# A change to a kernel

A Trainium2 kernel in Tile for eight cores. Each change is traced through the code before it is run; then its result is given, and at the end why.

## The inputs

From the reference program:

~~~python
kernel_name = 'mk_xattn_ffn_d1_seqx_r4_cd7249'
~~~

The reference program's inputs, by name, type and shape, before any split over the cores:

~~~text
x: bfloat16 [64, 128, 256]
ctx_1024: bfloat16 [64, 128, 256]
L0_xattn_Wq: bfloat16 [256, 256]
L0_xattn_bq: bfloat16 [256]
L0_xattn_Wk: bfloat16 [256, 256]
L0_xattn_bk: bfloat16 [256]
L0_xattn_Wv: bfloat16 [256, 256]
L0_xattn_bv: bfloat16 [256]
L0_xattn_Wo: bfloat16 [256, 256]
L0_xattn_bo: bfloat16 [256]
L0_ffn_kernel_router_DE: bfloat16 [256, 8]
L0_ffn_kernel_gating_EDF: bfloat16 [8, 256, 512]
L0_ffn_kernel_up_EDF: bfloat16 [8, 256, 512]
L0_ffn_kernel_down_EFD: bfloat16 [8, 512, 256]
~~~

## The kernel

This version passes the check below.

~~~python
import concourse.tile as tile
import concourse.bass as bass
from concourse import mybir
from concourse.libnrt import PhysicalAddress, logical_to_physical_core_id, get_dma_mask_from_physical
from concourse.masks import make_identity
BF = mybir.dt.bfloat16
F32 = mybir.dt.float32
I32 = mybir.dt.int32
U32 = mybir.dt.uint32
AF = mybir.ActivationFunctionType
ALU = mybir.AluOpType
AX = mybir.AxisListType
ET = mybir.EngineType
NH = 2
T = 4
TOK = T * 128
NE = 8
ND = (2 * TOK - NE) // 128
NB = NE + ND
WC = 3072
NWD = 5
NC = 2
XW = 129
BIG = 1 << 20
def input_shard_spec():
    s = (("core_a", "core_b", "hbm"), None, None)
    return {"x": s, "ctx_1024": s}
def kernel(tc, ins, outs):
    nc = tc.nc
    out = outs[0]
    ov = out.rearrange("(r b) s d -> s r b d", r=8)
    ovr = out.rearrange("(r b) s d -> r b s d", r=8)
    groups = [list(range(8))]
    with (
        tc.sbuf_pool(name="cst", bufs=1) as cst,
        tc.tile_pool(name="dr", bufs=1, space=bass.MemoryType.DRAM) as dr,
        tc.sbuf_pool(name="wk", bufs=2) as wk,
        tc.psum_pool(name="pss", bufs=4) as pss,
        tc.psum_pool(name="psm", bufs=4) as psm,
    ):
        rcv = [nc.dram_tensor(f"rcv{h}", [8, T // NC, 128, 256], BF, kind="Internal") for h in range(NH * NC)]
        res = [cst.tile([128, T, 256], BF, name=f"res{h}") for h in range(NH)]
        with tc.collective(replica_groups=groups, shared_outs=[r[:] for r in rcv], sems=NH * NC) as cc:
            build(tc, nc, ins, ov, ovr, cst, dr, wk, pss, psm, rcv, res, cc)
def build(tc, nc, ins, ov, ovr, cst, dr, wk, pss, psm, rcv, res, cc):
    V, S, G, P, SP = nc.vector, nc.scalar, nc.gpsimd, nc.tensor, nc.sync
    pid = SP.partition_id()
    S.preload_act_table_set("natural_log_exp_and_others")
    x_sb, c_sb = [], []
    for h in range(NH):
        xt = cst.tile([128, T, 256], BF, name=f"x{h}")
        ct = cst.tile([128, T, 256], BF, name=f"c{h}")
        x_sb.append(xt)
        c_sb.append(ct)
    def load_xc(h):
        SP.dma_start(out=x_sb[h][:], in_=ins["x"][h * T:(h + 1) * T].rearrange("b s d -> s b d"))
        S.dma_start(out=c_sb[h][:], in_=ins["ctx_1024"][h * T:(h + 1) * T].rearrange("b s d -> s b d"))
    load_xc(0)
    Wq = cst.tile([128, 2, 256], BF, name="Wq")
    Wk = cst.tile([128, 2, 256], BF, name="Wk")
    Wv = cst.tile([128, 2, 256], BF, name="Wv")
    WoX = cst.tile([128, 2, 264], BF, name="WoX")
    for t_, n_ in ((Wq, "L0_xattn_Wq"), (Wk, "L0_xattn_Wk"), (Wv, "L0_xattn_Wv")):
        SP.dma_start(out=t_[:], in_=ins[n_].rearrange("(k p) n -> p k n", p=128))
    brow = cst.tile([8, 128], BF, name="brow")
    for i, n_ in enumerate(("bq", "bk", "bo")):
        S.dma_start(out=brow[2 * i:2 * i + 2, :], in_=ins["L0_xattn_" + n_].rearrange("(m p) -> m p", p=128))
    bvb = cst.tile([128, 256], BF, name="bvb")
    bob_ = cst.tile([128, 256], BF, name="bob_")
    S.dma_start(out=bob_[:], in_=ins["L0_xattn_bo"][:].partition_broadcast(128))
    S.dma_start(out=bvb[:], in_=ins["L0_xattn_bv"][:].partition_broadcast(128))
    SP.dma_start(out=WoX[:, :, 0:256], in_=ins["L0_xattn_Wo"].rearrange("(k p) n -> p k n", p=128))
    Wr = cst.tile([128, 2, 8], BF, name="Wr")
    S.dma_start(out=Wr[:], in_=ins["L0_ffn_kernel_router_DE"].rearrange("(k p) n -> p k n", p=128))
    for h in range(1, NH):
        load_xc(h)
    NROW = NE * TOK
    xg_d = [nc.dram_tensor(f"xgd{h}", [NROW, XW], I32, kind="Internal") for h in range(NH)]
    y_d = [nc.dram_tensor(f"yd{h}", [2 * TOK, 256], BF, kind="Internal") for h in range(NH)]
    zt = cst.tile([128, XW], I32, name="zt")
    G.memset(zt[:], 0)
    def zfill(h):
        for q in range(0, NROW, 1024):
            a = min(1024, NROW - q) // 128
            SP.dma_start(out=xg_d[h][q:q + a * 128, :].rearrange("(p a) c -> p a c", a=a), in_=zt[:].unsqueeze(1).to_broadcast([128, a, XW]))
    zfill(0)
    We = cst.tile([128, NE, WC], BF, name="We")
    for e in range(NE):
        for o, n_, k in ((0, "kernel_gating_EDF", 2), (1024, "kernel_up_EDF", 2), (2048, "kernel_down_EFD", 4)):
            SP.dma_start(
                out=We[:, e, o:o + 1024].rearrange("p (k n) -> p k n", k=k),
                in_=ins["L0_ffn_" + n_][e].rearrange("(k p) n -> p k n", p=128),
            )
    zfill(1)
    wp_d = nc.dram_tensor("wpd", [NE, 128, WC], BF, kind="Internal")
    def pack(lo, hi):
        for e in range(lo, hi):
            SP.dma_start(out=wp_d[e], in_=We[:, e, :])
    pack(0, 4)
    ident = cst.tile([128, 128], BF, name="ident")
    make_identity(nc, ident[:])
    ones = cst.tile([128, 128], BF, name="ones")
    V.memset(ones[:], 1.0)
    tri = cst.tile([128, 128], BF, name="tri")
    G.affine_select(out=tri[:], in_=ones[:], pattern=[[1, 128]], compare_op=ALU.is_gt, fill=0.0, base=0, channel_multiplier=-1)
    def iota_f(name, shape, pattern, base, cm):
        ti = cst.tile(shape, I32, name=name + "_i")
        G.iota(ti[:], pattern=pattern, base=base, channel_multiplier=cm)
        tf = cst.tile(shape, F32, name=name)
        conv.append((tf, ti))
        return tf
    mhalf = cst.tile([128, T], F32, name="mhalf")
    G.memset(mhalf[:], -0.5)
    epsc = cst.tile([128, 1], F32, name="epsc")
    V.memset(epsc[:], 1e-5)
    def scatter(key, **kw):
        i = G.indirect_dma_start(**kw)
        tc.declare_no_dep(i.ins, group=key, reason="the index lists of these scatters are disjoint")
        tc.add_to_no_dep_group(key, i.ins)
        return i
    xr, Vaug = [], []
    for h in range(NH):
        t_ = cst.tile([128, T, 2, XW], I32, name=f"xr{h}")
        G.iota(t_[:, :, :, 128], pattern=[[256, T], [1, 2]], base=0, channel_multiplier=2)
        xr.append(t_)
        va = cst.tile([128, T, 16, 17], BF, name=f"va{h}")
        G.memset(va[:, :, :, 16:17], 1.0)
        Vaug.append(va)
    x2L = [cst.tile([128, T, 264], F32, name=f"x2L{h}") for h in range(NH)]
    mv2 = [cst.tile([128, T, 2], F32, name=f"mvb{h}") for h in range(NH)]
    xb = [cst.tile([128, T, 264], F32, name=f"xb{h}") for h in range(NH)]
    rs2 = [cst.tile([128, T], F32, name=f"rsb{h}") for h in range(NH)]
    wts = [cst.tile([128, T, 2], F32, name=f"wts{h}") for h in range(NH)]
    recs = [cst.tile([128, T, 16], F32, name=f"recs{h}") for h in range(NH)]
    QKV = [None] * NH
    Wc = cst.tile([128, 2, 2, 8], BF, name="Wc")
    MLO = cst.tile([128, 2, 8], BF, name="MLO")
    ebr = cst.tile([128, 8], BF, name="ebr")
    V.memset(ebr[:], 0.0)
    Ms = [cst.tile([128, T, 8], BF, name=f"Ms{h}") for h in range(NH)]
    tops = [cst.tile([128, T, 8], F32, name=f"top{h}") for h in range(NH)]
    idxs = [cst.tile([128, T, 2], I32, name=f"idx{h}") for h in range(NH)]
    ohs = [cst.tile([128, T, 2, 8], F32, name=f"oh{h}") for h in range(NH)]
    late = {(NH - 1, t): cst.tile([128, 16, 16], BF, name=f"ob{t}") for t in range(T - 2, T)}
    def setup_late():
        for tf, ti in conv:
            V.tensor_copy(tf[:], ti[:])
        yield
        sp_ = psm.tile([128, 16], F32, name="mm")
        for k in range(2):
            P.matmul(sp_[:, 0:8], lhsT=ones[:], rhs=Wr[:, k, :], start=(k == 0), stop=(k == 1))
        wc = cst.tile([128, 2, 8], F32, name="wc")
        V.scalar_tensor_tensor(out=wc[:], in0=sp_[:, 0:8].unsqueeze(1).to_broadcast([128, 2, 8]), scalar=-1.0 / 256, in1=Wr[:], op0=ALU.mult, op1=ALU.add)
        V.tensor_copy(Wc[:, 0, :, :], wc[:])
        V.tensor_tensor(out=Wc[:, 1, :, :], in0=wc[:], in1=Wc[:, 0, :, :], op=ALU.subtract)
        bob = cst.tile([128, 2, 128], BF, name="bob")
        for k in range(2):
            V.tensor_scalar(out=bob[:, k, :], in0=ones[:], scalar1=bcol[:, 4 + k:5 + k], scalar2=None, op0=ALU.mult)
        yield
        wot = psm.tile([128, 2, 256], BF, name="mm")
        for kd in range(2):
            for m in range(2):
                P.transpose(wot[:, kd, m * 128:(m + 1) * 128], WoX[:, m, kd * 128:(kd + 1) * 128], ident[:])
        WoT = cst.tile([128, 2, 256], BF, name="WoT")
        V.tensor_copy(WoT[:], wot[:])
        sp2 = psm.tile([128, 16], F32, name="mm")
        for i in range(4):
            P.matmul(sp2[:, 0:8], lhsT=bob[:, i % 2, :], rhs=Wc[:, i // 2, i % 2, :], start=(i == 0), stop=(i == 3))
        for h in range(NH):
            V.tensor_copy(xb[h][:, :, 256:264], sp2[:, 0:8].unsqueeze(1).to_broadcast([128, T, 8]))
        yield
        mps = psm.tile([128, 2, 8], F32, name="mm")
        for m in range(2):
            for i in range(4):
                P.matmul(mps[:, m, :], lhsT=WoT[:, i % 2, m * 128:(m + 1) * 128], rhs=Wc[:, i // 2, i % 2, :], start=(i == 0), stop=(i == 3))
        V.tensor_copy(WoX[:, :, 256:264], mps[:])
        V.tensor_tensor(out=MLO[:], in0=mps[:], in1=WoX[:, :, 256:264], op=ALU.subtract)
        V.tensor_copy(ebr[0:1, :], iota8[0:1, 0, :])
        V.tensor_scalar(out=ebr[0:1, :], in0=ebr[0:1, :], scalar1=float(TOK), scalar2=None, op0=ALU.mult)
        yield
    def rstd(o, var):
        G.tensor_scalar(out=o, in0=var, scalar1=1e-5, scalar2=None, op0=ALU.add)
        G.tensor_tensor(out=o, in0=o, in1=mhalf[:, 0:o.shape[1]], op=ALU.pow)
    bcol = cst.tile([128, 6], F32, name="bcol")
    modd = cst.tile([128, 1], F32, name="modd")
    meven = cst.tile([128, 1], F32, name="meven")
    pi = cst.tile([128, 1], I32, name="pi")
    G.iota(pi[:], pattern=[[0, 1]], base=0, channel_multiplier=1)
    conv = []
    iota8 = iota_f("iota8", [128, 1, 8], [[0, 1], [1, 8]], 0, 0)
    jrow = iota_f("jrow", [128, ND], [[1, ND]], 0, 0)
    b128 = iota_f("b128", [128, 1, T - 1], [[0, 1], [128, T - 1]], 128, 0)
    pcol = iota_f("pcol", [128, 1], [[0, 1]], 0, 1)
    def masks():
        par = cst.tile([128, 1], I32, name="par")
        V.tensor_scalar(out=par[:], in0=pi[:], scalar1=4, scalar2=1, op0=ALU.logical_shift_right, op1=ALU.bitwise_and)
        V.tensor_copy(modd[:], par[:])
        V.tensor_scalar(out=meven[:], in0=modd[:], scalar1=-1.0, scalar2=1.0, op0=ALU.mult, op1=ALU.add)
    def bias_cols():
        bps = psm.tile([128, 8], BF, name="mm")
        P.transpose(bps[:, 0:6], brow[0:6, :], ident[0:6, 0:6])
        V.tensor_copy(bcol[:], bps[:, 0:6])
    def prep(h):
        st = wk.tile([128, T, 6], F32, name="st")
        mv = wk.tile([128, T, 2], F32, name="mv")
        rs = wk.tile([128, T], F32, name="rs")
        nm = wk.tile([128, T], F32, name="nm")
        xn = wk.tile([128, T, 256], BF, name="xn", bufs=1)
        def tp(src, name, eng):
            ps = psm.tile([128, 2, TOK], BF, name="mm")
            for t in range(T):
                for k in range(2):
                    P.transpose(ps[:, k, t * 128:(t + 1) * 128], src[:, t, k * 128:(k + 1) * 128], ident[:])
            o = wk.tile([128, 2, TOK], BF, name=name)
            if eng is S:
                S.copy(o[:], ps[:])
            else:
                V.tensor_copy(o[:], ps[:])
            return o
        for t in range(T):
            V.bn_stats(out=st[:, t, :], in_=x_sb[h][:, t, :])
        for t in range(T):
            V.bn_aggr(out=mv[:, t, :], in_=st[:, t, :])
        S.activation(rs[:], mv[:, :, 1], AF.Ln, bias=epsc[:])
        S.activation(rs[:], rs[:], AF.Exp, scale=-0.5)
        cT = tp(c_sb[h], "cT", S)
        yield
        if h == 0:
            masks()
        V.scalar_tensor_tensor(out=nm[:], in0=mv[:, :, 0], scalar=-1.0, in1=rs[:], op0=ALU.mult, op1=ALU.mult)
        for t in range(T):
            V.tensor_scalar(out=xn[:, t, :], in0=x_sb[h][:, t, :], scalar1=rs[:, t:t + 1], scalar2=nm[:, t:t + 1], op0=ALU.mult, op1=ALU.add)
        if h == 0:
            bias_cols()
        yield
        KT = wk.tile([128, 2, TOK], BF, name="KT")
        def kproj(m):
            ps = psm.tile([128, TOK], F32, name="mm")
            for k in range(2):
                P.matmul(ps[:], lhsT=Wk[:, k, m * 128:(m + 1) * 128], rhs=cT[:, k, :], start=(k == 0), stop=(k == 1))
            S.activation(KT[:, m, :], ps[:], AF.Identity, bias=bcol[:, 2 + m:3 + m])
        xnT = tp(xn, "xnT", V)
        kproj(0)
        yield
        kproj(1)
        Qm = wk.tile([128, 2, T, 2, 128], BF, name="Qm")
        for m in range(2):
            ps = psm.tile([128, TOK], F32, name="mm")
            for k in range(2):
                P.matmul(ps[:], lhsT=Wq[:, k, m * 128:(m + 1) * 128], rhs=xnT[:, k, :], start=(k == 0), stop=(k == 1))
            qt = wk.tile([128, T, 128], BF, name="qt")
            S.activation(qt[:].rearrange("p t q -> p (t q)"), ps[:], AF.Identity, bias=bcol[:, m:m + 1])
            V.tensor_scalar(out=Qm[:, m, :, 0, :], in0=qt[:], scalar1=meven[:], scalar2=None, op0=ALU.mult)
            (G if h else V).tensor_scalar(out=Qm[:, m, :, 1, :], in0=qt[:], scalar1=modd[:], scalar2=None, op0=ALU.mult)
            if m == 1:
                QKV[h] = [KT, Qm, None]
            yield
        va = Vaug[h]
        for t in range(0, T, 2):
            ps = psm.tile([128, 2, 256], F32, name="mm")
            for u in range(2):
                for k in range(2):
                    P.matmul(ps[:, u, :], lhsT=cT[:, k, (t + u) * 128:(t + u + 1) * 128], rhs=Wv[:, k, :], start=(k == 0), stop=(k == 1))
            for u in range(2):
                V.tensor_tensor(out=va[:, t + u, :, 0:16], in0=ps[:, u, :].rearrange("p (a b) -> p a b", b=16), in1=bvb[:].rearrange("p (a b) -> p a b", b=16), op=ALU.add)
            yield
        for t in range(T):
            G.tensor_tensor(out=xb[h][:, t, 0:256], in0=x_sb[h][:, t, :], in1=bob_[:], op=ALU.add)
        QKV[h][2] = tp(x_sb[h], "xT", S)
        yield
    def scores_fast(h, t, g, E_):
        KT, Qm, xT = QKV[h]
        s_ps = pss.tile([128, 512], F32, name="sc")
        for m in range(2):
            P.matmul(
                s_ps[:, m * 256:(m + 1) * 256], lhsT=KT[32 * g:32 * g + 32, m, t * 128:(t + 1) * 128],
                rhs=Qm[32 * g:32 * g + 32, m, t, :, :], start=True, stop=True, tile_position=(32 * g, 0),
            )
        S.activation(E_[:, g].rearrange("p a b c -> p (a b c)"), s_ps[:], AF.Exp, scale=0.25)
    def scores_max(h, t):
        KT, Qm, xT = QKV[h]
        E_ = wk.tile([128, 4, 2, 2, 128], BF, name="E_")
        for g in range(4):
            s_ps = pss.tile([128, 512], F32, name="sc")
            for m in range(2):
                for pr in range(2):
                    P.matmul(
                        s_ps[:, (2 * m + pr) * 128:(2 * m + pr + 1) * 128], lhsT=Qm[32 * g:32 * g + 32, m, t, pr, :],
                        rhs=KT[32 * g:32 * g + 32, m, t * 128:(t + 1) * 128], start=True, stop=True, tile_position=(32 * g, 0),
                    )
            mx = wk.tile([128, 4], F32, name="mx")
            V.tensor_reduce(out=mx[:], in_=s_ps[:].rearrange("p (a b) -> p a b", b=128), axis=AX.X, op=ALU.max)
            V.tensor_scalar(out=mx[:], in0=mx[:], scalar1=-0.25, scalar2=None, op0=ALU.mult)
            Eq = wk.tile([128, 4, 128], BF, name="Eq")
            for i in range(4):
                S.activation(Eq[:, i, :], s_ps[:, i * 128:(i + 1) * 128], AF.Exp, scale=0.25, bias=mx[:, i:i + 1])
            et = psm.tile([128, 4, 128], BF, name="mm")
            for i in range(4):
                P.transpose(et[:, i, :], Eq[:, i, :], ident[:])
            V.tensor_copy(E_[:, g].rearrange("p a b c -> p (a b c)"), et[:].rearrange("p a b -> p (a b)"))
        return E_
    def newE():
        return wk.tile([128, 4, 2, 2, 128], BF, name="E_")
    r0 = [None]
    def pull():
        if r0[0] is not None:
            run(r0[0], 2)
    def av(h, t, E_):
        va = Vaug[h]
        o_ps = psm.tile([128, 16, 17], F32, name="mm")
        for hd in range(16):
            m, g, pr = hd // 8, (hd % 8) // 2, hd % 2
            P.matmul(o_ps[:, hd, :], lhsT=E_[:, g, m, pr, :], rhs=va[:, t, hd, :], start=True, stop=True)
        rec = recs[h][:, t, :]
        V.reciprocal(rec, o_ps[:, :, 16])
        pull()
        ob = late[h, t] if (h, t) in late else wk.tile([128, 16, 16], BF, name="ob")
        V.tensor_tensor(out=ob[:], in0=o_ps[:, :, 0:16], in1=rec.unsqueeze(2).to_broadcast([128, 16, 16]), op=ALU.mult)
        pull()
        return ob
    def ot(ob):
        ops = psm.tile([128, 2, 128], BF, name="mm")
        for k in range(2):
            P.transpose(ops[:, k, :], ob[:, 8 * k:8 * k + 8, :].rearrange("p a b -> p (a b)"), ident[:])
        oT = wk.tile([128, 2, 128], BF, name="oT")
        S.copy(oT[:], ops[:])
        pull()
        return oT
    def x2(h, t, oT):
        xT = QKV[h][2]
        x2p = psm.tile([128, 264], F32, name="mm")
        for k in range(2):
            P.matmul(x2p[:], lhsT=oT[:, k, :], rhs=WoX[:, k, :], start=(k == 0), stop=False)
        for k in range(2):
            P.matmul(x2p[:, 256:264], lhsT=oT[:, k, :], rhs=MLO[:, k, :], start=False, stop=False)
        for i in range(4):
            P.matmul(x2p[:, 256:264], lhsT=xT[:, i % 2, t * 128:(t + 1) * 128], rhs=Wc[:, i // 2, i % 2, :], start=False, stop=(i == 3))
        V.tensor_tensor(out=x2L[h][:, t, :], in0=x2p[:], in1=xb[h][:, t, :], op=ALU.add)
        pull()
        st2 = wk.tile([128, 6], F32, name="st2")
        V.max(out=tops[h][:, t, :], in_=x2L[h][:, t, 256:264])
        V.bn_stats(out=st2[:], in_=x2L[h][:, t, 0:256])
        pull()
        ix = wk.tile([128, 8], U32, name="ix")
        V.max_index(out=ix[:], in_max=tops[h][:, t, :], in_values=x2L[h][:, t, 256:264])
        V.bn_aggr(out=mv2[h][:, t, :], in_=st2[:])
        pull()
        ixf = wk.tile([128, 2, 1], F32, name="ixf")
        V.tensor_copy(ixf[:, :, 0], ix[:, 0:2])
        return ixf
    def rs_act(h, t):
        S.activation(rs2[h][:, t:t + 1], mv2[h][:, t, 1:2], AF.Ln, bias=epsc[:])
        S.activation(rs2[h][:, t:t + 1], rs2[h][:, t:t + 1], AF.Exp, scale=-0.5)
    def onehot(h, t, ixf):
        V.tensor_tensor(out=ohs[h][:, t], in0=iota8[:].to_broadcast([128, 2, 8]), in1=ixf[:].to_broadcast([128, 2, 8]), op=ALU.is_equal)
    def onesum(h, t):
        V.tensor_tensor(out=Ms[h][:, t, :], in0=ohs[h][:, t, 0, :], in1=ohs[h][:, t, 1, :], op=ALU.add)
    def route(h, t, oT):
        onehot(h, t, x2(h, t, oT))
        onesum(h, t)
    def ranks(h, t):
        rp = psm.tile([128, 8], F32, name="mm")
        P.matmul(rp[:], lhsT=ones[:], rhs=ebr[:], start=True, stop=False)
        for j in range(t):
            P.matmul(rp[:], lhsT=ones[:], rhs=Ms[h][:, j, :], start=False, stop=False)
        P.matmul(rp[:], lhsT=tri[:], rhs=Ms[h][:, t, :], start=False, stop=True)
        return rp
    def slots(h, t):
        rp = ranks(h, t)
        A = wk.tile([128, 2, 8], F32, name="A")
        V.tensor_tensor(out=A[:], in0=ohs[h][:, t], in1=rp[:].unsqueeze(1).to_broadcast([128, 2, 8]), op=ALU.mult)
        pull()
        with nc.allow_low_precision(reason="one nonzero integer term per row"):
            V.tensor_reduce(out=idxs[h][:, t, :], in_=A[:], axis=AX.X, op=ALU.add)
        pull()
    def scat(h, t):
        for k in range(2):
            scatter(
                f"sx{h}", out=xg_d[h][:], out_offset=bass.IndirectOffsetOnAxis(ap=idxs[h][:, t, k:k + 1], axis=0),
                in_=xr[h][:, t, k, :], in_offset=None, bounds_check=NROW - 1, oob_is_err=False,
            )
    def ln2(h, t):
        nm2 = wk.tile([128, 1], F32, name="nm2")
        V.scalar_tensor_tensor(out=nm2[:], in0=mv2[h][:, t, 0:1], scalar=-1.0, in1=rs2[h][:, t:t + 1], op0=ALU.mult, op1=ALU.mult)
        pull()
        xrb = xr[h][:].bitcast(BF)
        V.tensor_scalar(out=xrb[:, t, 0, 0:256], in0=x2L[h][:, t, 0:256], scalar1=rs2[h][:, t:t + 1], scalar2=nm2[:], op0=ALU.mult, op1=ALU.add)
        pull()
        G.tensor_copy(xr[h][:, t, 1, 0:128], xr[h][:, t, 0, 0:128])
    def attention_max(h):
        for t in range(T):
            ob = av(h, t, scores_max(h, t))
            if (h, t) in late:
                continue
            route(h, t, ot(ob))
            rs_act(h, t)
            ln2(h, t)
            slots(h, t)
            if h == 0:
                scat(h, t)
    def run(gen, n=1 << 20):
        for _ in range(n):
            if next(gen, run) is run:
                return
    oks = cst.tile([128, NH], F32, name="oks")
    def guard(h):
        ok = wk.tile([128, T * 16], F32, name="ok")
        rv_ = recs[h][:].rearrange("p t a -> p (t a)")
        V.tensor_scalar(out=ok[:], in0=rv_, scalar1=1e-30, scalar2=None, op0=ALU.is_ge)
        V.scalar_tensor_tensor(out=ok[:], in0=rv_, scalar=1e30, in1=ok[:], op0=ALU.is_le, op1=ALU.mult)
        V.tensor_reduce(out=oks[:, h:h + 1], in_=ok[:], axis=AX.X, op=ALU.add)
    def verdict():
        okb = wk.tile([128, 1], BF, name="okb")
        V.tensor_tensor(out=okb[:], in0=oks[:, 0:1], in1=oks[:, 1:2], op=ALU.add)
        fp = psm.tile([128, 1], F32, name="mm")
        P.matmul(fp[:], lhsT=ones[:], rhs=okb[:], start=True, stop=True)
        bad = cst.tile([128, 1], I32, name="bad")
        V.tensor_scalar(out=bad[:], in0=fp[:], scalar1=128.0 * T * 16 * NH - 0.5, scalar2=None, op0=ALU.is_lt)
        return bad
    def b3(ap, n):
        return ap.unsqueeze(2).to_broadcast([128, T, n])
    blk = [None] * NH
    keep = {}
    def kt(shape, dt, name):
        if name not in keep:
            keep[name] = cst.tile(shape, dt, name=name)
        return keep[name]
    def blocktab(h):
        f = lambda n, sh=(128, T, 8), d=F32: wk.tile(list(sh), d, name=n)
        cp = psm.tile([128, 8], F32, name="mm")
        for t in range(T):
            P.matmul(cp[:], lhsT=ones[:], rhs=Ms[h][:, t, :], start=(t == 0), stop=(t == T - 1))
        n = f("n", (128, 8))
        V.tensor_copy(n[:], cp[:])
        yield
        nb4 = f("nb4", (128, 8, T - 1))
        V.tensor_tensor(out=nb4[:], in0=n[:].unsqueeze(2).to_broadcast([128, 8, T - 1]), in1=b128[:].to_broadcast([128, 8, T - 1]), op=ALU.is_gt)
        yield
        nb = f("nb", (128, 8))
        V.tensor_reduce(out=nb[:], in_=nb4[:], axis=AX.X, op=ALU.add)
        yield
        C = f("C", (128, 1, 8))
        V.tensor_tensor_scan(out=C[:, 0, :], data0=nb[:], data1=nb[:], initial=0.0, op0=ALU.add, op1=ALU.bypass)
        yield
        val = kt([128, NB], I32, f"val{h}")
        V.tensor_scalar(out=val[:, 0:NE], in0=n[:], scalar1=pcol[:], scalar2=None, op0=ALU.is_gt)
        yield
        des = kt([128, NB], I32, f"des{h}")
        G.memset(des[:], BIG)
        sh = (128, ND, 8)
        le = f("le", sh)
        bj = lambda ap: ap.unsqueeze(2).to_broadcast(list(sh))
        V.tensor_tensor(out=le[:], in0=C[:].to_broadcast(list(sh)), in1=bj(jrow[:]), op=ALU.is_le)
        yield
        ej = f("ej", (128, ND))
        V.tensor_reduce(out=ej[:], in_=le[:], axis=AX.X, op=ALU.add)
        yield
        le2 = f("le2", sh)
        V.tensor_tensor(out=le2[:], in0=le[:], in1=nb[:].unsqueeze(1).to_broadcast(list(sh)), op=ALU.mult)
        yield
        cx = f("cx", (128, ND))
        V.tensor_reduce(out=cx[:], in_=le2[:], axis=AX.X, op=ALU.add)
        yield
        bjv = f("bjv", (128, ND))
        V.scalar_tensor_tensor(out=bjv[:], in0=jrow[:], scalar=1.0, in1=cx[:], op0=ALU.add, op1=ALU.subtract)
        yield
        V.tensor_scalar(out=bjv[:], in0=bjv[:], scalar1=128.0, scalar2=None, op0=ALU.mult)
        yield
        tab = kt([128, 3, ND], I32, f"tab{h}")
        V.tensor_copy(tab[:, 2, :], ej[:])
        yield
        V.tensor_scalar(out=tab[:, 1, :], in0=ej[:], scalar1=7.0, scalar2=None, op0=ALU.min)
        yield
        rowf = f("rowf", (128, ND))
        V.scalar_tensor_tensor(out=rowf[:], in0=ej[:], scalar=float(TOK), in1=bjv[:], op0=ALU.mult, op1=ALU.add)
        yield
        V.tensor_scalar(out=tab[:, 0, :], in0=rowf[:], scalar1=float(NROW - 128), scalar2=None, op0=ALU.min)
        yield
        V.tensor_tensor(out=le[:], in0=iota8[:].to_broadcast(list(sh)), in1=bj(ej[:]), op=ALU.is_equal)
        yield
        V.tensor_tensor(out=le[:], in0=le[:], in1=n[:].unsqueeze(1).to_broadcast(list(sh)), op=ALU.mult)
        yield
        nj = f("nj", (128, ND))
        V.tensor_reduce(out=nj[:], in_=le[:], axis=AX.X, op=ALU.add)
        yield
        V.tensor_tensor(out=nj[:], in0=nj[:], in1=bjv[:], op=ALU.subtract)
        yield
        V.tensor_scalar(out=val[:, NE:NB], in0=nj[:], scalar1=pcol[:], scalar2=None, op0=ALU.is_gt)
        yield
        blk[h] = (tab, val, des)
    def weights(h):
        f = lambda n, sh=(128, T, 8), d=F32: wk.tile(list(sh), d, name=n)
        top = tops[h]
        ex, den = f("ex"), f("den")
        V.tensor_tensor(out=ex[:], in0=top[:], in1=b3(top[:, :, 0], 8), op=ALU.subtract)
        V.tensor_tensor(out=ex[:], in0=ex[:], in1=b3(rs2[h][:], 8), op=ALU.mult)
        S.activation(ex[:], ex[:], AF.Tanh, scale=0.5)
        V.tensor_scalar(out=den[:], in0=ex[:], scalar1=-1.0, scalar2=1.0, op0=ALU.mult, op1=ALU.add)
        V.reciprocal(den[:], den[:])
        V.scalar_tensor_tensor(out=ex[:], in0=ex[:], scalar=1.0, in1=den[:], op0=ALU.add, op1=ALU.mult)
        sm = f("sm", (128, T))
        V.tensor_reduce(out=sm[:], in_=ex[:], axis=AX.X, op=ALU.add)
        V.reciprocal(sm[:], sm[:])
        d = f("d", (128, T))
        V.tensor_tensor(out=d[:], in0=ex[:, :, 0], in1=ex[:, :, 1], op=ALU.subtract)
        V.tensor_tensor(out=d[:], in0=d[:], in1=sm[:], op=ALU.mult)
        S.activation(d[:], d[:], AF.Tanh, scale=0.5)
        for k in range(2):
            V.tensor_scalar(out=wts[h][:, :, k], in0=d[:], scalar1=0.5 - k, scalar2=0.5, op0=ALU.mult, op1=ALU.add)
    xsl, wdl = [[], []], [[], []]
    wds = [cst.tile([128, 1, WC], BF, name=f"wd{i}") for i in range(NWD)]
    def fetch_x(h):
        xv = xg_d[h][:].rearrange("(e r) c -> r e c", r=TOK)
        for q in range(0, NE, 4):
            if ("xs", h, q) not in keep:
                keep["xs", h, q] = wk.tile([128, 4, XW], I32, name="xs", bufs=4)
            SP.dma_start(out=keep["xs", h, q][:], in_=xv[0:128, q:q + 4, :])
    def load_x(h):
        for q in range(0, NE, 4):
            xg = keep["xs", h, q]
            for i in range(4):
                xsl[h].append(xg[:, i, :])
    def load_des(h):
        tab, val, des = blk[h]
        for q in range(0, NE, 4):
            V.copy_predicated(des[:, q:q + 4], val[:, q:q + 4], keep["xs", h, q][:, :, 128])
    def load_xg(h, lo=0, hi=ND):
        tab, val, des = blk[h]
        for i in range(lo, hi):
            rr = nc.values_load(tab[0:1, 0, i:i + 1], engines=(ET.SP,), min_val=0, max_val=NROW - 128, skip_runtime_bounds_check_because="clamped to the last block")
            xg = wk.tile([128, XW], I32, name="xg", bufs=NH * ND)
            keep["w", h, i] = xg, wds[(h * ND + i) % NWD]
            SP.dma_start(out=xg[:], in_=xg_d[h][bass.ds(rr, 128), :])
    def load_w(h, lo, hi):
        tab, val, des = blk[h]
        for i in range(lo, hi):
            er = nc.values_load(tab[0:1, 1, i:i + 1], engines=(ET.SP,), min_val=0, max_val=7, skip_runtime_bounds_check_because="clamped to the last expert")
            when, src = {}, We[:, bass.ds(er, 1), :]
            if h or i >= NWD:
                cr = nc.values_load(tab[0:1, 2, i:i + 1], engines=(ET.SP,), min_val=0, max_val=8, skip_runtime_bounds_check_because="number of experts that end before this block")
                src = wp_d[bass.ds(er, 1)].rearrange("e p c -> p e c")
                when = dict(cond=(cr < NE), cond_hint=True)
            SP.dma_start(out=keep["w", h, i][1][:], in_=src, **when)
    def load_d(h, lo, hi):
        tab, val, des = blk[h]
        for i in range(lo, hi):
            xg, wd = keep["w", h, i]
            V.copy_predicated(des[:, NE + i:NE + i + 1], val[:, NE + i:NE + i + 1], xg[:, 128:129])
            xsl[h].append(xg[:])
            wdl[h].append(wd[:, 0, :])
    def trans(xg):
        xb_ = xg.bitcast(BF)
        tp_ = psm.tile([128, 2, 128], BF, name="mm")
        for k in range(2):
            P.transpose(tp_[:, k, :], xb_[:, k * 128:(k + 1) * 128], ident[:])
        xgT = wk.tile([128, 2, 128], BF, name="xgT", bufs=4)
        V.tensor_copy(xgT[:], tp_[:])
        return xgT
    def up_gate(xgT, w):
        gp = pss.tile([128, 512], F32, name="sc")
        up = pss.tile([128, 512], F32, name="sc")
        for ps, o in ((gp, 0), (up, 1024)):
            for m in range(4):
                for k in range(2):
                    P.matmul(ps[:, m * 128:(m + 1) * 128], lhsT=w[:, o + k * 512 + m * 128:o + k * 512 + m * 128 + 128], rhs=xgT[:, k, :], start=(k == 0), stop=(k == 1))
        sl = wk.tile([128, 512], BF, name="sl", bufs=3)
        S.activation(sl[:], gp[:], AF.Silu)
        hT = wk.tile([128, 4, 128], BF, name="hT", bufs=3)
        V.tensor_tensor(out=hT[:].rearrange("p a b -> p (a b)"), in0=up[:], in1=sl[:], op=ALU.mult)
        return hT
    def down(h, j, hT, w):
        yp = psm.tile([128, 256], F32, name="mm")
        for k in range(4):
            P.matmul(yp[:], lhsT=hT[:, k, :], rhs=w[:, 2048 + k * 256:2048 + (k + 1) * 256], start=(k == 0), stop=(k == 3))
        ys = wk.tile([128, 256], BF, name="ys", bufs=8)
        S.copy(ys[:], yp[:])
        scatter(
            f"sy{h}", out=y_d[h][:], out_offset=bass.IndirectOffsetOnAxis(ap=blk[h][2][:, j:j + 1], axis=0),
            in_=ys[:], in_offset=None, bounds_check=2 * TOK - 1, oob_is_err=False,
        )
    def weight(h, j):
        return We[:, j, :] if j < NE else wdl[h][j - NE]
    def moe(jobs, after=None):
        jobs = list(jobs)
        tq = [trans(xsl[h][j]) for h, j in jobs[:2]]
        prev = None
        for i, (h, j) in enumerate(jobs):
            w = weight(h, j)
            cur = (h, j, up_gate(tq.pop(0), w), w)
            if i + 2 < len(jobs):
                h2, j2 = jobs[i + 2]
                tq.append(trans(xsl[h2][j2]))
            if prev is not None:
                down(*prev)
            if after and i - 1 in after:
                after[i - 1]()
            prev = cur
            yield
        down(*prev)
        yield
    def gather_y(h):
        yv = y_d[h][:].rearrange("(t p k) d -> p t (k d)", p=128, k=2)
        yc = wk.tile([128, T, 2, 256], BF, name="yc", bufs=1)
        for c in range(NC):
            t0, t1 = c * T // NC, (c + 1) * T // NC
            SP.dma_start(out=yc[:, t0:t1].rearrange("p t k d -> p t (k d)"), in_=yv[:, t0:t1])
        keep["yc"] = yc
    def combine(h, t):
        yc = keep["yc"]
        tmp = wk.tile([128, 256], F32, name="tmp")
        V.scalar_tensor_tensor(out=tmp[:], in0=yc[:, t, 0, :], scalar=wts[h][:, t, 0:1], in1=x2L[h][:, t, 0:256], op0=ALU.mult, op1=ALU.add)
        V.scalar_tensor_tensor(out=res[h][:, t, :], in0=yc[:, t, 1, :], scalar=wts[h][:, t, 1:2], in1=tmp[:], op0=ALU.mult, op1=ALU.add)
    def send(h, c):
        t0, t1 = c * T // NC, (c + 1) * T // NC
        i = h * NC + c
        for arm in tc.SwitchCoreId([ET.Pool]):
            me = arm.logical % 8
            here = int(arm) % 128
            if me == 0:
                cc.wait_entry_barrier(synchronizes=[rcv[i][:]])
            else:
                dst = logical_to_physical_core_id(arm.logical - me, arm.node_id_4)
                pa = PhysicalAddress.from_phys(dst, node_id=arm.node_id_4)
                cc.remote_dma(rcv[i][me].rearrange("b s d -> s b d"), res[h][:, t0:t1, :], remote_sem=cc.sems[i], pid=pa.pnc, routing_id=pa.rid, dma_engine_mask=get_dma_mask_from_physical(here, dst))
    def own(h, c):
        t0, t1 = c * T // NC, (c + 1) * T // NC
        SP.dma_start(out=ov[:, 0, h * T + t0:h * T + t1, :], in_=res[h][:, t0:t1, :])
    def receive(h):
        for c in range(NC):
            t0, t1 = c * T // NC, (c + 1) * T // NC
            i = h * NC + c
            own(h, c)
            for arm in tc.SwitchCoreId([ET.Pool]):
                here = int(arm) % 128
                if arm.logical % 8 == 0:
                    tot = 0
                    for r in range(1, 8):
                        ph = logical_to_physical_core_id(arm.logical + r, arm.node_id_4)
                        tot += bin(get_dma_mask_from_physical(ph, here)).count("1")
                    cc.wait_inc(cc.sems[i], tot, acquire=[rcv[i][:]])
            SP.dma_start(out=ovr[1:8, h * T + t0:h * T + t1], in_=rcv[i][1:8], cond=(pid < 1), cond_hint=True)
    def chain(*gens):
        for g_ in gens:
            yield from g_
    tiles = [(h, t) for h in range(NH) for t in range(T)]
    NT = len(tiles)
    with tc.manual_schedule(engines={ET.PE, ET.Activation, ET.DVE, ET.Pool}):
        p0 = prep(0)
        run(p0, 5)
        p1 = prep(1)
        def first(g_):
            next(g_)
            yield
        ext = chain(p0, first(p1), setup_late(), p1)
        Es, obs, oTs = {}, {}, {}
        ok = lambda i: 0 <= i < NT
        for i in range(NT):
            Es[i] = newE()
            scores_fast(*tiles[i], 0, Es[i])
            if ok(i - 3):
                rs_act(*tiles[i - 3])
            scores_fast(*tiles[i], 1, Es[i])
            scores_fast(*tiles[i], 2, Es[i])
            if ok(i - 2):
                oTs[i - 2] = ot(obs.pop(i - 2))
            if ok(i - 3):
                ln2(*tiles[i - 3])
            run(ext, 1)
            if ok(i - 1):
                obs[i - 1] = av(*tiles[i - 1], Es.pop(i - 1))
            scores_fast(*tiles[i], 3, Es[i])
            if ok(i - 3):
                slots(*tiles[i - 3])
                if i - 3 < T:
                    scat(*tiles[i - 3])
                if i - 3 == T - 1:
                    fetch_x(0)
            if ok(i - 2):
                route(*tiles[i - 2], oTs.pop(i - 2))
            if i - 1 == T:
                guard(0)
            run(ext, (4, 3)[i] if i < 2 else 2)
        bt = blocktab(0)
        run(bt, 1)
        av(*tiles[NT - 1], Es.pop(NT - 1))
        guard(1)
        bad = verdict()
        run(bt)
    flag = nc.values_load(bad[0:1, 0:1], min_val=0, max_val=1, skip_runtime_bounds_check_because="result of a comparison")
    with tc.If(flag > 0):
        attention_max(0)
        attention_max(1)
        fetch_x(0)
        run(blocktab(0))
    load_x(0)
    def rest_of_b(i):
        if i == 0:
            scat(NH - 1, 0)
            for h, t in late:
                keep["oT", t] = ot(late[h, t])
        if i in (0, 1):
            t = T - 2 + i
            route(NH - 1, t, keep["oT", t])
        if i == 2:
            rstd(rs2[NH - 1][:, T - 3:T], mv2[NH - 1][:, T - 3:T, 1])
            for t in range(T - 3, T):
                ln2(NH - 1, t)
        if i in (2, 3, 4):
            slots(NH - 1, T - 5 + i)
            scat(NH - 1, T - 5 + i)
        if i == 10:
            fetch_x(NH - 1)
    rest = [(0, i) for i in range(NWD, ND)], [(1, i) for i in range(ND)]
    with tc.manual_schedule(engines={ET.PE, ET.SP}):
        jobs = [(0, j) for j in range(NB)] + [(1, j) for j in range(NB)]
        hooks = {NB - 1: lambda: gather_y(0), NB + 9: lambda: receive(0)}
        for t in range(T):
            hooks[NB + 3 + t // 2] = lambda t=t: [combine(0, t - 1), combine(0, t)]
        hooks[NB + 5] = lambda: [send(0, c) for c in range(NC)]
        m1 = moe(jobs, hooks)
        for i in range(len(jobs) + 1):
            run(m1, 1)
            if i == 0:
                for d_ in range(NWD):
                    load_xg(0, d_, d_ + 1)
                    load_w(0, d_, d_ + 1)
                load_xg(0, NWD)
                pack(4, NE)
                load_des(0)
            if i == 4:
                load_d(0, 0, NWD)
            r_ = rest[i >= NB]
            if i >= NE and r_:
                h_, d_ = r_.pop(0)
                load_w(h_, d_, d_ + 1)
            if NWD <= i - 5 < ND:
                load_d(0, i - 5, i - 4)
            if 0 <= i - NB - 5 < ND:
                load_d(1, i - NB - 5, i - NB - 4)
            rest_of_b(i)
            if i == 8:
                weights(0)
            if i == 10:
                weights(1)
            if i == 7:
                run(blocktab(1))
            if i == 10:
                load_x(1)
                load_xg(1)
            if i == NB:
                load_des(1)
    with tc.manual_schedule(engines={ET.SP}):
        gather_y(1)
        for c in range(NC):
            for t in range(c * T // NC, (c + 1) * T // NC):
                combine(1, t)
            send(1, c)
        receive(1)
~~~

## The check

Each version is built for the chip and then run in the instruction-level simulator with its race detector on. The run must end, and the outputs must be finite and agree with the reference within bounds. A version can fail by a data race, a semaphore race, a deadlock, NaN or inf, wrong values, a read of memory that it has not written, or a refusal by the build. The simulator fills memory that was never written with NaN and refuses most reads of bytes that still belong to an earlier tile. Tile gives a tile its slot at its first write; tiles of one tag take their slots in the order in which the code first writes them, while other ready work may be reordered; a deadlock over slots is found when the kernel is built.

## Change 1, to the kernel above

~~~diff
--- before.py
+++ after.py
@@ -141,7 +141,7 @@
     tops = [cst.tile([128, T, 8], F32, name=f"top{h}") for h in range(NH)]
     idxs = [cst.tile([128, T, 2], I32, name=f"idx{h}") for h in range(NH)]
     ohs = [cst.tile([128, T, 2, 8], F32, name=f"oh{h}") for h in range(NH)]
-    late = {(NH - 1, t): cst.tile([128, 16, 16], BF, name=f"ob{t}") for t in range(T - 2, T)}
+    late = {(NH - 1, t): cst.tile([128, 16, 16], BF, name=f"ob{t}") for t in range(T - 3, T)}
     def setup_late():
         for tf, ti in conv:
             V.tensor_copy(tf[:], ti[:])
@@ -322,7 +322,7 @@
         ops = psm.tile([128, 2, 128], BF, name="mm")
         for k in range(2):
             P.transpose(ops[:, k, :], ob[:, 8 * k:8 * k + 8, :].rearrange("p a b -> p (a b)"), ident[:])
-        oT = wk.tile([128, 2, 128], BF, name="oT")
+        oT = wk.tile([128, 2, 128], BF, name="oT", bufs=3)
         S.copy(oT[:], ops[:])
         pull()
         return oT
@@ -536,7 +536,7 @@
         for i in range(lo, hi):
             er = nc.values_load(tab[0:1, 1, i:i + 1], engines=(ET.SP,), min_val=0, max_val=7, skip_runtime_bounds_check_because="clamped to the last expert")
             when, src = {}, We[:, bass.ds(er, 1), :]
-            if h or i >= NWD:
+            if h:
                 cr = nc.values_load(tab[0:1, 2, i:i + 1], engines=(ET.SP,), min_val=0, max_val=8, skip_runtime_bounds_check_because="number of experts that end before this block")
                 src = wp_d[bass.ds(er, 1)].rearrange("e p c -> p e c")
                 when = dict(cond=(cr < NE), cond_hint=True)
@@ -661,7 +661,7 @@
                 rs_act(*tiles[i - 3])
             scores_fast(*tiles[i], 1, Es[i])
             scores_fast(*tiles[i], 2, Es[i])
-            if ok(i - 2):
+            if ok(i - 2) and tiles[i - 2] not in late:
                 oTs[i - 2] = ot(obs.pop(i - 2))
             if ok(i - 3):
                 ln2(*tiles[i - 3])
@@ -669,13 +669,13 @@
             if ok(i - 1):
                 obs[i - 1] = av(*tiles[i - 1], Es.pop(i - 1))
             scores_fast(*tiles[i], 3, Es[i])
-            if ok(i - 3):
+            if ok(i - 3) and i < NT - 1:
                 slots(*tiles[i - 3])
                 if i - 3 < T:
                     scat(*tiles[i - 3])
                 if i - 3 == T - 1:
                     fetch_x(0)
-            if ok(i - 2):
+            if ok(i - 2) and tiles[i - 2] not in late:
                 route(*tiles[i - 2], oTs.pop(i - 2))
             if i - 1 == T:
                 guard(0)
@@ -695,19 +695,17 @@
     load_x(0)
     def rest_of_b(i):
         if i == 0:
-            scat(NH - 1, 0)
-            for h, t in late:
-                keep["oT", t] = ot(late[h, t])
-        if i in (0, 1):
-            t = T - 2 + i
-            route(NH - 1, t, keep["oT", t])
-        if i == 2:
-            rstd(rs2[NH - 1][:, T - 3:T], mv2[NH - 1][:, T - 3:T, 1])
-            for t in range(T - 3, T):
+            for t in range(1, T):
+                keep["oT", t] = ot(late[NH - 1, t])
+        if i < T - 1:
+            route(NH - 1, i + 1, keep["oT", i + 1])
+        if i == 3:
+            rstd(rs2[NH - 1][:, 1:T], mv2[NH - 1][:, 1:T, 1])
+            for t in range(1, T):
                 ln2(NH - 1, t)
-        if i in (2, 3, 4):
-            slots(NH - 1, T - 5 + i)
-            scat(NH - 1, T - 5 + i)
+        if 2 <= i < 2 + T:
+            slots(NH - 1, i - 2)
+            scat(NH - 1, i - 2)
         if i == 10:
             fetch_x(NH - 1)
     rest = [(0, i) for i in range(NWD, ND)], [(1, i) for i in range(ND)]
@@ -725,7 +723,6 @@
                     load_xg(0, d_, d_ + 1)
                     load_w(0, d_, d_ + 1)
                 load_xg(0, NWD)
-                pack(4, NE)
                 load_des(0)
             if i == 4:
                 load_d(0, 0, NWD)
@@ -747,6 +744,7 @@
             if i == 10:
                 load_x(1)
                 load_xg(1)
+                pack(4, NE)
             if i == NB:
                 load_des(1)
     with tc.manual_schedule(engines={ET.SP}):
~~~

### Trace

1. The hunks in order.
   - `late` grows from t=2,3 to t=1,2,3 of h=1: one more `[128,16,16]` BF tile, 512 bytes per partition.
   - `oT` gets `bufs=3`: another 512 bytes.
   - `load_w` tests `if h:` in place of `if h or i >= NWD:`. Blocks 5 and 6 of h=0 now copy from `We` with no `cond`.
   - The tile loop skips `ot` and `route` for late tiles, and skips `slots` at i=7.
   - `rest_of_b` is rescheduled: three `ot` calls, routes at i=0..2, `rstd` at 3, slots and scatters at 2..5.
   - `pack(4, NE)` moves from i=0 to i=10.

2. Constants: T=4, TOK=512, NE=8, ND=1016//128=7, NB=15, NWD=5, NT=8. The growth is about 1 KiB per partition; the total cannot be formed from the printed lines alone.

3. Late tile (1,1): who writes `ob1` before its read? `av` runs for tile 5 at i=6 and takes `late[h, t]`. Tile 6 is done at i=7 and tile 7 after the loop. `ot` in `rest_of_b(0)` follows all three. In the `If` branch, `attention_max(1)` rewrites the same three tiles and continues past them. Each is written on either path.

4. Does three live `oT` tiles deadlock? At i=0, `ot` runs for t=1,2,3, and the readers (`route`) come at i=0,1,2. The tag has three slots, and earlier `oT` tiles have had their `x2` matmuls issued in the tile loop (tile 4's at i=6) or inside the branch. All three can be written before the first route. In PSUM, each `ot` releases its `mm` tile after `S.copy`, so the four slots turn over.

5. Slots and ranks of h=1. `slots(1,0)` at i=2 reads `Ms[1][:,0]` and `ohs[1][:,0]`, written by the route of tile 4 at loop trip 6. `ln2(1,0)` ran at trip 7, where `ok(4)` holds, and `rs_act` of that tile just before it. `scat(1,0)` at i=2 therefore has its rows. At i=3, `rstd` covers columns 1..3, whose `mv2` came from routes at i=0..2; `ln2` follows, then `slots(1,1)`. The last is `slots(1,3)` at i=5, whose `ranks` reads `Ms` 0..3, all written. `blocktab(1)` at i=7, `fetch_x(1)` and `weights(1)` at i=10 come later. Dropping slots at trip 7 loses only tile 4, since trips 3..6 cover h=0, and `fetch_x(0)` is issued at trip 6. The operands of `rstd` are three-column SBUF tiles on Pool, which is legal.

6. `pack` at i=10: does any reader of `wp_d[4:8]` come first? `rest[0]` holds (0,5) and (0,6), popped at i=8 and 9, and these now read `We`. `rest[1]` starts at i=15. Every h=1 read thus follows the pack in program order, with Tile's dependency on the DRAM tensor between them. This closes.

7. The new unconditional copies: which buffer do they write, and is it still in use? `keep["w", h, i] = xg, wds[(h * ND + i) % NWD]`, so (0,5) gets `wds[0]` and (0,6) gets `wds[1]`. Blocks 0 and 1 of h=0 own the same tiles. They are jobs 8 and 9, as `weight` gives `wdl[h][j - NE]`.

8. `moe` by hand. On trip i it issues `up_gate` for job i, then `down(*prev)` for job i-1, then yields.
   - Loop i=8: `run(m1,1)` issues `up_gate` of job 8 from `wds[0]` columns 0..2047 and `down` of job 7. Then `i >= NE and r_` holds and `load_w(0,5,6)` writes all 3072 columns of `wds[0]`.
   - Loop i=9: `up_gate` of job 9 from `wds[1]`, then `down` of job 8, which reads `wds[0]` columns 2048..3071. Then `load_w(0,6,7)` overwrites `wds[1]`.
   - Loop i=10: `down` of job 9 reads `wds[1]`.
   So each copy stands in program order before the `down` of the earlier block. Tile keeps that order: the copy waits for the `up_gate` reads, and the `down` waits for the copy. There is no race; the down weights are simply another block's.

9. Why does this not spoil the earlier version? There the copy carried `cond=(cr < NE)`. `cr` is `ej`, the number of experts whose overflow blocks end before this one. With five or fewer overflow blocks `cr` is 8, the copy is skipped, and `wds[0]` keeps block 0's weights. 1024 assignments over eight experts average 128 each, so about four overflow blocks is ordinary.

10. Without the condition, an absent block 5 has `er = min(8, 7) = 7`, so expert 7's weights land in `wds[0]` and `wds[1]`. Does any valid row depend on them? Block 0 belongs to the lowest-numbered expert with more than 128 tokens, and exists unless every count is exactly 128. `load_d(0, 0, NWD)` gives its valid rows real `des` indices, so their `ys` rows are scattered into `y_d[0]` and combined. These rows get the right gate and up weights but expert 7's down weights. Block 1 suffers the same unless its expert is 7. The values stay finite.

11. h=1 still has the condition, and its first write, (1,0) into `wds[2]` at loop 15, follows job 10's `down` at loop 11. Nothing new arises there.

12. Weighing. The moved routing, slots and pack close. The overwrite of `wds[0]` and `wds[1]` before the `down` of jobs 8 and 9 holds on every schedule, for every core with an overflow block whose expert is not 7. Only overflow tokens are touched, so the remaining doubt is whether the bounds would tolerate them. The forecast is finite but wrong outputs.

Verdict before the run: it gives wrong values (chance of passing: 24 in 100).

### Result

The version was refused by the build.

~~~text
ValueError: Not enough space for pool "wk" with 77.625 kb per partition, max_allocated=0 in MemoryType.SB. There was 76.65625 kb per partition left
Pool allocated at kernel.py:43
~~~

## Trying a fix

Pool `wk` asks for 77.625 kb per partition and 76.65625 kb is left, so 992 bytes are missing. The new `late` tile takes 512 bytes of `cst`, and `bufs=3` on `oT` adds 512 to `wk`; before the change 32 bytes were spare. A repair must return 992 bytes. `WoT` holds 1024 bytes of `cst` for `setup_late` alone, and the slots of `hT`, equally large, stand idle until `moe`. Steps 7 to 10 found a second fault: the copies of (0,5) and (0,6) precede the `down` of jobs 8 and 9. The same slip sits in h=1: (1,5) and (1,6), when present, overwrite `wds[2]` and `wds[3]` at trips 20 and 21, before jobs 23 and 24. Each copy must follow the `down` of the block five places earlier.

~~~diff
--- before.py
+++ after.py
@@ -162,5 +162,5 @@
             for m in range(2):
                 P.transpose(wot[:, kd, m * 128:(m + 1) * 128], WoX[:, m, kd * 128:(kd + 1) * 128], ident[:])
-        WoT = cst.tile([128, 2, 256], BF, name="WoT")
+        WoT = wk.tile([128, 2, 256], BF, name="hT", bufs=3)
         V.tensor_copy(WoT[:], wot[:])
         sp2 = psm.tile([128, 16], F32, name="mm")
@@ -728,5 +728,5 @@
                 load_d(0, 0, NWD)
             r_ = rest[i >= NB]
-            if i >= NE and r_:
+            if r_ and i > r_[0][0] * NB + NE + r_[0][1] - NWD:
                 h_, d_ = r_.pop(0)
                 load_w(h_, d_, d_ + 1)
~~~

`cst` shrinks by 1024 bytes and `wk` keeps its size, so 77.65625 kb faces 77.625 and 32 bytes stay spare. `WoT` is last read in the tile loop, before the first `hT`. The copies now stand at trips 9 and 10 for h=0 and 19 to 25 for h=1, each after the old block's `down` and before its own job. The risks are the thin space margin and the late SP copies behind `receive(0)`; neither forms a cycle. Chance of passing: 85 in 100.

The patched version passed the check.

The run confirms that `wk` fits and that the outputs agree in the simulator; the patched version was not run on a chip. The patch cures the space fault. Its reordering of copies was not tested alone, and no run shows a sixth overflow block. Behind `receive(0)` stands one copy, (1,6), not several "late SP copies". The h=1 copies give up four trips of lead; sharing `xgT` slots with `bob` could free 512 bytes more.

## Why change 1 failed

A pool must fit in what the pools and tiles before it leave in a partition; the rule comes from the message. Before the change, spare bytes alone protected these lines. The second rule is that a read traced after a copy sees the copy's bytes, since Tile keeps program order on a tile. There the `cond` protected the shared `wds` buffers, and only with five or fewer overflow blocks.

The trace in hindsight. Step 2 went wrong: "the total cannot be formed from the printed lines alone". It counted the growth rightly as 1 KiB, then dropped the check. Every `wk` shape and `bufs` is printed, so that pool can be summed. Adding `cst` in the same way against the roughly 208 KiB that the Trainium skill's SBUF page calls usable would have shown a kernel nearly full. Step 12 inherits the gap: it names the tolerance of the bounds as the remaining doubt, while the space was still unchecked.

Steps 7 to 10 hold on the printed order, but the failing version was never built, so no run showed their wrong values. Step 9 is right that the guard protects with five or fewer overflow blocks, and it protects no further: with a sixth, the starting kernel makes the same early copy at i=8. Step 11 looks at (1,0) only and passes over (1,5) and (1,6). The patched version moves these copies as well; nothing printed shows a run that needs it.

To carry over. When a change adds a tile or raises `bufs`, sum every tag of the pools in padded bytes, even for 1 KiB of growth, because the kernel may have only tens of bytes left.
